# A change to a kernel

A Trainium2 kernel in raw Bass. Each change is traced through the code before it is run; then its result is given, and at the end why.

## The inputs

From the reference program:

~~~python
kernel_name = 'mk_prb_d2_jaxref_r8_61ae59'
~~~

The reference program's inputs, by name, type and shape:

~~~text
L0_attn_x: float32 [4, 512, 128]
L0_attn_down_w: float32 [128, 256]
L0_attn_down_b: float32 [256]
L0_attn_up_w: float32 [256, 128]
L0_attn_up_b: float32 [128]
L0_attn_wq: float32 [256, 256]
L0_attn_wk: float32 [256, 256]
L0_attn_wv: float32 [256, 256]
L0_attn_wo: float32 [256, 256]
L0_attn_W1: float32 [2, 128, 128]
L0_attn_b1: float32 [2, 1, 128]
L0_attn_ttt_ln_w: float32 [2, 128]
L0_attn_ttt_ln_b: float32 [2, 128]
L0_attn_lr_w: float32 [2, 1, 256]
L0_attn_lr_b: float32 [2]
L0_attn_tok_idx: float32 [16]
L0_attn_post_w: float32 [256]
L0_attn_post_b: float32 [256]
L0_attn_ln_w: float32 [256]
L0_attn_ln_b: float32 [256]
L0_ffn_cn_w1: float32 [128, 128]
L0_ffn_cn_b1: float32 [128]
L0_ffn_cn_w2: float32 [128, 64]
L0_ffn_cn_b2: float32 [64]
L0_ffn_cn_w3: float32 [64, 32]
L0_ffn_cn_b3: float32 [32]
L0_ffn_cn_w4: float32 [32, 1]
L0_ffn_cn_b4: float32 [1]
L0_ffn_gc_w1: float32 [128, 64]
L0_ffn_gc_b1: float32 [64]
L0_ffn_gc_w2: float32 [64, 32]
L0_ffn_gc_b2: float32 [32]
L0_ffn_gc_w3: float32 [32, 1]
L0_ffn_gc_b3: float32 [1]
L0_ffn_adaptive_range: float32 [1]
L1_attn_W_x: float32 [256, 128]
L1_attn_b_x: float32 [256]
L1_attn_W_g: float32 [256, 128]
L1_attn_b_g: float32 [256]
L1_attn_conv_w: float32 [256, 1, 3]
L1_attn_conv_b: float32 [256]
L1_attn_A_raw: float32 [256, 16]
L1_attn_B_ssm: float32 [256, 16]
L1_attn_C_ssm: float32 [256, 16]
L1_attn_W_dt: float32 [256, 128]
L1_attn_b_dt: float32 [256]
L1_attn_W_out: float32 [128, 256]
L1_attn_b_out: float32 [128]
L1_attn_ln_g: float32 [128]
L1_attn_ln_b: float32 [128]
L1_ffn_gate_w: float32 [128, 8]
L1_ffn_w1: float32 [8, 128, 64]
L1_ffn_b1: float32 [8, 64]
L1_ffn_w2: float32 [8, 64, 128]
L1_ffn_b2: float32 [8, 128]
~~~

## The kernel

This version passes the check below. Parts that the changes do not touch are left out, as marked.

~~~python
import math
from contextlib import ExitStack
import concourse.bass as bass
import numpy as np
from concourse import mybir
F32 = mybir.dt.float32
U32 = mybir.dt.uint32
ACT = mybir.ActivationFunctionType
ALU = mybir.AluOpType
AX = mybir.AxisListType.X
P = 128
B, L, D = 4, 512, 128
TOK = B * L
NT = TOK // P
TPB = L // P
H, F, K = 2, 128, 16
HD = H * F
STEPS = L // K
# ... lines 19 to 23 left out
NCH = L // TC
# ... lines 25 to 75 left out
def build(nc, a, const, out):
    ctx = ExitStack()
    with ctx, nc.allow_non_contiguous_dma(reason="bias columns and token regrouping"):
        at, ncol = constant_columns()
        taken = set()
        def unique(name):
            while name in taken:
                name += "_"
            taken.add(name)
# ... lines 85 to 98 left out
        region1 = sb("region1", [P, 2 * B * L])
# ... lines 100 to 146 left out
def layer0_in(nc, a, const, out, g):
# ... lines 148 to 150 left out
    with ExitStack() as c:
# ... lines 152 to 188 left out
        with ExitStack() as c1:
# ... lines 190 to 222 left out
            def scan_constants(ch, dve):
# ... lines 224 to 227 left out
                ch.link(nc.vector.tensor_tensor(m0.ti[:], con("inv")[:, 0:K], m0.tok[:], ALU.add))
# ... lines 229 to 234 left out
                ch.mark(nc.vector.tensor_reduce(m0.wmean[:], m0.w0[:], AX, ALU.add))
                dve.wait_ge(biases_read, 5)
                ch.mark(nc.vector.tensor_reduce(m0.bmean[:], m0.b1r[:], AX, ALU.add))
# ... lines 238 to 242 left out
                for h in range(H):
                    ch.mark(nc.vector.tensor_scalar(m0.w0c[:, h, :], m0.w0[:, h, :], m0.wmean[:, h:h + 1], None, ALU.subtract))
                ch.link(nc.vector.tensor_scalar(m0.bias0[:], m0.b1r[:], m0.bmean[:, 0:1], None, ALU.subtract))
                dve.sem_inc(biases_read, 1)
            with nc.Block() as block:
# ... lines 248 to 297 left out
                def _(dve):
# ... lines 299 to 313 left out
                    def turned_copy(b):
                        dve.wait_ge(xnT_mm, b + 1)
                        ch.mark(nc.vector.tensor_copy(xnT[:, b * L:(b + 1) * L], bank[4 + b][:, :]))
                        turned_at.append(ch.n)
                    for b in range(B):
# ... lines 319 to 321 left out
                        for i in range(b * TPB, (b + 1) * TPB):
                            nc.vector.tensor_scalar(xn[:, i, :], xt[:, i, :], mv[:, i, 0:1], rstd[:, i:i + 1],
                                                    ALU.subtract, ALU.mult).then_inc(xn_done, 1)
# ... lines 325 to 329 left out
                    for n in range(8):
                        t, m = divmod(n, 2)
                        dve.wait_ge(sig_done, n + 1)
                        if n == 2:
                            dve.wait_ge(proj_in, loads[proj_in])
                            for h in range(H):
                                nc.vector.tensor_tensor(w4[:, :, h, F:2 * F], w4[:, :, h, 0:F],
                                                        wv[:, :, h * F:h * F + F], ALU.subtract).then_inc(w4_done, 1)
                            nc.vector.tensor_scalar(lrb[:], lrb[:], 0.5, None, ALU.mult).then_inc(biases_read, 1)
                        nc.vector.scalar_tensor_tensor(out=hT[:, m, t * 512:(t + 1) * 512], in0=bank[n % 4][:, :],
                                                       scalar=down_b[:, m:m + 1], in1=sig[:, n % 2, :],
                                                       op0=ALU.add, op1=ALU.mult).then_inc(hT_done, 1)
                    ch.link(nc.vector.tensor_reduce(mean[:], xnT[:, :].rearrange("p (b l) -> p b l", b=B), AX, ALU.add))
                    nc.vector.tensor_scalar(mean[:], mean[:], 1.0 / L, None, ALU.mult).then_inc(mean_done, 1)
# ... lines 344 to 351 left out
                    nc.vector.tensor_tensor(up_bias[:], bank[4][0:D, HD:HD + 1], upb_raw[:], ALU.add).then_inc(biases_read, 1)
# ... lines 353 to 358 left out
                    nc.vector.tensor_scalar(alpha[:], alpha[:], arange[:, 0:1], 0.1, ALU.mult, ALU.add).then_inc(coefs_done, 1)
                    for cyc in range(CYC):
                        for b in range(B):
# ... lines 362 to 372 left out
                            if cyc + 1 < CYC:
                                ins = nc.vector.tensor_tensor(xs[cyc + 1][:, cols(b)], xs[cyc][:, cols(b)], move[:, b % 2, :], ALU.add)
                            else:
                                ins = nc.vector.scalar_tensor_tensor(out=ffnT[:, cols(b)], in0=xs[cyc][:, cols(b)],
                                                                     scalar=up_bias[:, 0:1], in1=move[:, b % 2, :],
                                                                     op0=ALU.add, op1=ALU.add)
                            ins.then_inc(upd, 1)
                @block.tensor
                def _(pe):
# ... lines 382 to 430 left out
                    for n in range(8):
                        t, m = divmod(n, 2)
# ... lines 433 to 501 left out
                def _(act):
                    left = units()
                    def rows_of(i, h):
# ... lines 505 to 509 left out
                        act.activation(stage[:, i % 2, h, 3 * F:RC], src[:, 3 * F:RC], ACT.Tanh, bias=lrb[:, h:h + 1],
                                       scale=0.5).then_inc(lr_done, 1)
                    def fill():
                        rows_of(*next(left))
                    def gelu(dst, src, bias, mm, count, done):
                        act.wait_ge(mm, count)
                        act.activation(dst, src, ACT.Gelu, bias=bias).then_inc(done, 1)
# ... lines 517 to 523 left out
                    def couple(cyc, b):
# ... lines 525 to 528 left out
                        act.activation(tanh[:, b, :], wide(b)[:, :], ACT.Tanh, bias=half_b4[:], scale=0.5).then_inc(layer_act[3], 1)
# ... lines 530 to 534 left out
                        act.activation(coup[:, b, :], tanh[:, b, :], ACT.Identity, bias=alpha[:, b:b + 1],
                                       scale=beta[:, 0:1]).then_inc(coupled, 1)
# ... lines 537 to 539 left out
                    for b in range(B):
                        act.wait_ge(stats_done, b + 1)
                        s = slice(b * TPB, (b + 1) * TPB)
                        act.activation(std[:, s], mv[:, s, 1], ACT.Sqrt, bias=con("eps5")).then_inc(std_done, 1)
                    act.wait_ge(down_in, loads[down_in])
                    act.wait_ge(proj_in, loads[proj_in])
                    for n in range(8):
# ... lines 547 to 549 left out
                        act.activation(sig[:, n % 2, :], bank[n % 4][:, :], ACT.Sigmoid,
                                       bias=down_b[:, n % 2:n % 2 + 1]).then_inc(sig_done, 1)
# ... lines 552 to 568 left out
                    act.activation(gf[:], bank[6][:, 0:B], ACT.Tanh, bias=half_gb3[:], scale=0.5).then_inc(gc_act, 1)
# ... lines 570 to 589 left out
                def _(pool):
# ... lines 591 to 596 left out
                    for cyc in range(CYC):
                        for b in range(B):
# ... lines 599 to 609 left out
                            nc.gpsimd.tensor_tensor(tws[cyc + 1][:, cols(b)], tws[cyc][:, cols(b)], turn[:, b % 2, :],
                                                    ALU.subtract).then_inc(turn_done, 1)
# ... lines 612 to 622 left out
def ttt(nc, a, g):
# ... lines 624 to 630 left out
    with ExitStack() as c:
# ... lines 632 to 658 left out
        with nc.Block() as block:
# ... lines 660 to 773 left out
            def _(act):
# ... lines 775 to 786 left out
                def z_deviation(s):
                    act.wait_ge(var_done, s + 1)
                    nc.scalar.activation(std[:], mv[:, 1:2], ACT.Sqrt, bias=con("eps6")).then_inc(std_done, 1)
                def zbar_deviation(t):
                    act.wait_ge(bvar_done, t + 1)
                    nc.scalar.activation(bstd[:], bmv[:, 1:2], ACT.Sqrt, bias=con("eps6")).then_inc(bstd_done, 1)
                def scaled(s):
                    act.wait_ge(rr_done, s + 1)
                    act.wait_ge(v_order, MARKS * s + GY)
                    nc.scalar.activation(gyr[:], gy[:], ACT.Copy, scale=rr[:, 0:1]).then_inc(gyr_done, 1)
# ... lines 797 to 822 left out
            def _(pool):
                def prep(s, p):
# ... lines 825 to 829 left out
                    nc.gpsimd.tensor_tensor(cc[:, p % 2, :], gd[:], ggb[:], ALU.add).then_inc(cc_done, 1)
                    wait(pool, ob_done, s - 3)
                    nc.gpsimd.tensor_tensor(xqb[:, p, :], rows[:, p, R2:3 * F], gbr[:], ALU.add).then_inc(xqb_done, 1)
# ... lines 833 to 835 left out
                def output(t, p):
                    pool.wait_ge(brs_done, t + 1)
                    pool.sem_inc(waited, 1)
                    nc.gpsimd.tensor_scalar(xh[:], raw[:, p % 2, :], bmv[:, 0:1], brs[:, 0:1], ALU.subtract,
# ... lines 840 to 846 left out
                    nc.gpsimd.tensor_tensor(ob[:, p % 2, :], xg[:], xqb[:, p, :], ALU.add).then_inc(ob_done, 1)
# ... lines 848 to 857 left out
            def _(dve):
                def plain():
                    dve.sem_inc(waited, 1)
                def query_mask(s, p, read):
# ... lines 862 to 864 left out
                    nc.vector.scalar_tensor_tensor(out=pm[:, p % 2, :], in0=prep_bank[:, R2:R2 + P], scalar=1.0,
                                                   in1=tim[:], op0=ALU.add, op1=ALU.mult).then_inc(mask_done, 1)
                def pair_mask(s, p):
                    dve.wait_ge(gram_mm, s + 2)
                    nc.vector.scalar_tensor_tensor(out=pair[:, p % 2, :], in0=prep_bank[:, R2 + P:R2 + 2 * P],
                                                   scalar=1.0, in1=blkt[:], op0=ALU.add, op1=ALU.mult).then_inc(pair_done, 1)
# ... lines 871 to 880 left out
                def gradient(s, p, zbar, left):
# ... lines 882 to 900 left out
                    mark(nc.vector.scalar_tensor_tensor(out=pz, in0=z, scalar=mean, in1=g2[:],
                                                        op0=ALU.subtract, op1=ALU.mult))
# ... lines 903 to 906 left out
                    nc.vector.tensor_scalar(rr[:], rows[:, p, 3 * F:RC], 1.0, r[:, 0:1], ALU.add, ALU.mult).then_inc(rr_done, 1)
                    dve.wait_ge(cc_done, s + 1)
                    gys = mark(nc.vector.scalar_tensor_tensor(out=gy[:], in0=pz, scalar=r[:, 0:1], in1=cc[:, p % 2, :],
                                                              op0=ALU.mult, op1=ALU.add))
# ... lines 911 to 914 left out
                    need(mark(nc.vector.scalar_tensor_tensor(out=junk[:], in0=z, scalar=mean, in1=gy[:],
                                                             op0=ALU.subtract, op1=ALU.mult, accum_out=es[:])))
# ... lines 917 to 921 left out
                    nc.vector.scalar_tensor_tensor(out=grad[:, p % 2, :], in0=z, scalar=sc[:, 0:1], in1=gyr[:],
                                                   op0=ALU.mult, op1=ALU.subtract).then_inc(grad_done, 1)
# ... lines 924 to 934 left out
def layer0_out(nc, a, g):
# ... lines 936 to 938 left out
    with ExitStack() as c:
# ... lines 940 to 949 left out
        on = lambda n, s: 0 <= n - s < NT
        with nc.Block() as block:
# ... lines 952 to 959 left out
            def _(dve):
# ... lines 961 to 963 left out
                for n in range(TURNS):
# ... lines 965 to 971 left out
                    for part, ks in enumerate(((0, 1), (2,))):
                        ks = [k for k in ks if on(n, norms[k][0])]
                        if part and ks:
                            nc.vector.tensor_tensor(xt[:, ix, :], xt[:, ix, :], bank[5 - p][:, 0:D], ALU.add).then_inc(stats, 1)
# ... lines 976 to 994 left out
                    if on(n, 6):
                        nc.vector.tensor_scalar(xn1[:, ix, :], xt[:, ix, :], mv[:, p, 2, 0:1], rs[:, p, 2:3],
                                                ALU.subtract, ALU.mult).then_inc(norm_done, 1)
            @block.scalar
            def _(act):
                for n in range(TURNS):
                    p = n % 2
                    def deviation(part, ks):
                        act.wait_ge(var_done, 2 * n + 1 + part)
                        nc.scalar.activation(std[:, p, ks], mv[:, p, ks, 1], ACT.Sqrt, bias=con("eps5")).then_inc(std_done, 1)
# ... lines 1005 to 1017 left out
                    if on(n, 0):
                        nc.scalar.activation(yn[:, p, :], at[:, tile(n), :], ACT.Identity, bias=shift[:, p, 0:1],
                                             scale=rs[:, p, 0:1]).then_inc(act_norms, 1)
                    if on(n, 3):
                        nc.scalar.activation(y2[:, p, :], bank[3 - p][:, 0:HD], ACT.Identity, bias=shift[:, p, 1:2],
                                             scale=rs[:, p, 1:2]).then_inc(act_norms, 1)
# ... lines 1024 to 1060 left out
class Layer1:
    def __init__(self, nc, sb, sem, ffnT, region1):
# ... lines 1063 to 1069 left out
        self.bx, self.bg, self.bd, self.cb = (sb(n, [P, 2]) for n in ("bx", "bg", "bd", "cb"))
        self.cw = sb("cw", [P, 2, 3])
# ... lines 1072 to 1079 left out
    def load(self, eng, a):
# ... lines 1081 to 1092 left out
        for dst, name in ((self.bx, "b_x"), (self.bg, "b_g"), (self.bd, "b_dt"), (self.cb, "conv_b")):
            get(dst[:], A(name).rearrange("(k p) -> p k", k=2))
        get(self.cw[:], A("conv_w").rearrange("(k p) o w -> p k (o w)", k=2))
        for dst, name in ((self.out_b, "b_out"), (self.lng, "ln_g"), (self.lnb, "ln_b")):
            get(dst[:], A(name).partition_broadcast(P))
        for dst, name in ((self.a_raw, "A_raw"), (self.b_ssm, "B_ssm"), (self.c_ssm, "C_ssm")):
            get(dst[:], A(name).rearrange("(k p) s -> p k s", k=2))
        eng.wait_ge(self.cleared, 1)
        for q in range(4):
            get(self.b2[32 * q:32 * q + 2, :], M("b2")[2 * q:2 * q + 2])
    def clear(self, nc):
        nc.gpsimd.memset(self.b2[:], 0.0).then_inc(self.cleared, 1)
        for v in (self.win, self.wst, self.d0, self.kpad):
            nc.gpsimd.memset(v[:], 0.0).then_inc(self.cleared, 1)
def layer1(nc, a, out, g):
    sb, sem, con, bank, m1 = g["sb"], g["sem"], g["con"], g["bank"], g["m1"]
    xt, xn1, xn1T, lna_d = g["xt"], g["xn1"], g["xn1T"], g["lna_d"]
    gT, win, wst, d0, kpad, wT, w_outT = m1.gT, m1.win, m1.wst, m1.d0, m1.kpad, m1.wT, m1.w_outT
    a_raw, b_ssm, c_ssm, cw, cb = m1.a_raw, m1.b_ssm, m1.c_ssm, m1.cw, m1.cb
    NBC = B * NCH
    NU = 2 * B
    with ExitStack() as c:
        uT = sb("uT", [P, 2, TOK], c=c)
        shift, mx, sm = sb("fshift", [P, NT], c=c), sb("mx", [P, NT], c=c), sb("sm", [P, NT], c=c)
        idx = sb("idx", [P, NT, 8], U32, c=c)
        he = sb("he", [P, 8, 512], c=c)
        region1 = m1.region1
        gate = region1[:, :].rearrange("p (n l) -> p n l", n=NU)
        v = region1[:, :].rearrange("p (j n) -> p j n", j=NG)
        yT = region1[:, :].rearrange("p (k t) -> p k t", k=2)
        region2 = sb("region2", [P, NU * L], c=c)
        ab = region2[:, :].rearrange("p (n l) -> p n l", n=NU)
        wtap = region2[:, 0:NG * P].rearrange("p (j c) -> p j c", j=NG)
        W = 2 * (L + 2)
        region3 = sb("region3", [P, W + 4 * L], c=c)
        ub = region3[:, 0:W].rearrange("p (n l) -> p n l", n=2)
        cv, df = (region3[:, W + 2 * L * i:W + 2 * L * (i + 1)].rearrange("p (n l) -> p n l", n=2) for i in range(2))
        lg, ex, top, idf = (he[:, 0, NT * 8 * i:NT * 8 * (i + 1)].rearrange("p (i e) -> p i e", e=8) for i in range(4))
        x2 = region3[:, 0:2 * TC * NG].rearrange("p (c j) -> p c j", j=NG)
        ex2 = region3[:, 2 * TC * NG:3 * TC * NG].rearrange("p (j r) -> p j r", j=NG)
        state_flat = uT[:, :, :].rearrange("p k t -> p (k t)")
        state = state_flat.rearrange("p (j b c) -> p j b c", j=NG, b=B)
        region4 = sb("region4", [P, NBC * NG], c=c)
        lnar = region4[:, 0:NG * NS].rearrange("p (j s) -> p j s", j=NG)
        kex = region4[:, NG * NS:NG * NS + 2 * TC * NS].rearrange("p (k t s) -> p k t s", k=2, t=TC)
        gt = region4[:, 0:NT * P].rearrange("p (i q e) -> p i q e", i=NT, q=4)
        ybuf = region4[:, :].rearrange("p (n j) -> p n j", n=NBC)
        z = win[:, 0:NT, :]
        zg = win[:, NT:2 * NT, :]
        rl = he[:, 7, :]
        dtr, dtl = sb("dtr", [P, 2, B], c=c), sb("dtl", [P, 2], c=c)
        dt, t1 = sb("dt", [P, 2], c=c), sb("t1", [P, 2, NS], c=c)
        asp, bsp, lna, cbs = (sb(n, [P, 2, NS], c=c) for n in ("asp", "bsp", "lna", "cbs"))
        lnac, cbc, a32 = sb("lnac", [P, NG], c=c), sb("cbc", [P, NG], c=c), sb("a32", [P, NG], c=c)
        st, mv = sb("fst", [P, NT, 6], c=c), sb("fmv", [P, NT, 2], c=c)
        std, rs = sm, mx
        S = lambda *names: tuple(sem(n, c) for n in names)
        gate_mm, mx_done, ex_done, gates_done, gt_mm, gT_done, moe_order = S(
# ... lines 1151 to 1158 stand in the diff
            "ssm_v", "lna_out", "lna_in", "lnac_done", "win_done", "a32_done", "d0_done")
        v_done, x2_done, ex2_stage, wst_done, taps = S(
            "v_done", "x2_done", "ex2_stage", "wst_done", "taps")
        in_mm, scanned, y_mm, y_cp, y_tr = S("in_mm", "scanned", "y_mm", "y_cp", "y_tr")
        pool_stage, o_mm, var_done, std_done, shift_done, zn_done, stored = S(
            "pool_stage", "o_mm", "fvar_done", "fstd_done", "fshift_done",
            "zn_done", "stored")
        sum_done = [sem(f"sum_done_{e}", c) for e in ("pool", "vector")]
        half = lambda k: slice(k * P, (k + 1) * P)
        row = lambda b: slice(b * L, (b + 1) * L)
        quad = lambda q: slice(32 * q, 32 * q + 32)
        own = lambda q, k: slice(32 * q + TC * k, 32 * q + TC * k + TC)
        GJ = 512 // NBC
        group = lambda m: slice(GJ * m, GJ * m + GJ)
        out_banks, down_banks = bank[0:4], (bank[0], bank[1], bank[0], bank[4])
        pick_bank = lambda t, q: bank[(6, 7, 2, 3)[q] if t < 3 else 6 + q % 2]
        def scale_add(nc, eng, m):
            ts = slice(4 * m, 4 * m + 4)
            tt = nc.gpsimd.tensor_tensor if m < 2 else nc.vector.tensor_tensor
            eng.wait_ge(zn_done, 4 * m + 4)
            mine = sum_done[m // 2]
            tt(zg[:, ts, :], z[:, ts, :], m1.lng[:, None, :].broadcast_to([P, 4, D]), ALU.mult).then_inc(mine, 1)
            eng.wait_ge(mine, 2 * (m % 2) + 1)
            eng.wait_ge(y_done, m + 1)
            tt(zg[:, ts, :], zg[:, ts, :], xt[:, ts, :], ALU.add).then_inc(mine, 1)
        with nc.Block() as block:
            @block.tensor
            def _(pe):
                def up(t, q):
                    n = 4 * t + q
                    tok = slice(t * 512, t * 512 + 512)
                    if n >= 2:
                        pe.wait_ge(he_done, n - 1)
                    else:
                        pe.wait_ge(relu_done, NU - 1 + n)
                    nc.tensor.matmul(bank[4 + n % 2][:, :], m1.w1[:, q, :], xn1T[:, tok], start=True, stop=True).then_inc(up_mm, 1)
                def picks(t, qs):
                    tok = slice(t * 512, t * 512 + 512)
                    pe.wait_ge(gT_done, 4)
                    pe.wait_ge(gate_done, NU)
                    if t:
                        pe.wait_ge(gated, 4 * t + (qs[0] if t == 3 else 0))
                    for q in qs:
                        two = slice(32 * q, 32 * q + 2)
                        nc.tensor.matmul(pick_bank(t, q)[:, :], con("pick")[two, :], gT[two, tok], start=True, stop=True).then_inc(pick_mm, 1)
                def down(t):
                    pe.wait_ge(gated, 4 * t + 4)
                    s, v = ((u_done, NU), (u_done, NU), (y_done, 1), (he_done, 16))[t]
                    pe.wait_ge(s, v)
                    for i in range(4):
                        dst = down_banks[t][:, i * P:(i + 1) * P]
                        nc.tensor.matmul(dst, gT[:, t * 512 + i * P:t * 512 + (i + 1) * P], m1.b2[:], start=True, stop=False)
                        for q in range(4):
# ... lines 1212 to 1233 left out
                def u_product(n):
                    b, k = divmod(n, 2)
                    if n >= 2:
                        pe.wait_ge(u_done, n - 1)
                    nc.tensor.matmul(bank[n % 2][:, :], wT[:, 0, half(k)], xn1T[:, row(b)], start=True, stop=True).then_inc(u_mm, 1)
                def gate_product(n):
                    b, k = divmod(n, 2)
                    if n >= 2:
                        pe.wait_ge(gate_done, n - 1)
                    nc.tensor.matmul(bank[2 + n % 2][:, :], wT[:, 1, half(k)], xn1T[:, row(b)], start=True, stop=True).then_inc(g_mm, 1)
                def dt_product(n):
                    b, k = divmod(n, 2)
                    if n >= 2:
                        pe.wait_ge(relu_done, n - 1)
                    nc.tensor.matmul(bank[4 + n % 2][:, :], wT[:, 2, half(k)], xn1T[:, row(b)], start=True, stop=True).then_inc(dt_mm, 1)
# ... lines 1249 to 1269 left out
                for n in range(4, NU):
# ... lines 1271 to 1277 left out
                for n in range(NU):
# ... lines 1279 to 1284 left out
                    if n == 3:
                        pe.wait_ge(gT_done, 1)
                        turn_gates(2)
                        pe.wait_ge(gT_done, 2)
                        turn_gates(3)
                    if n == 5:
                        u_product(5)
                u_product(6)
                up(0, 0)
                u_product(7)
                up(0, 1)
                picks(0, range(4))
                up(0, 2)
                up(0, 3)
                for t in (1, 2):
                    up(t, 0)
                    up(t, 1)
                    picks(t, range(4))
                    down(t - 1)
                    up(t, 2)
                    up(t, 3)
                down(2)
                pe.wait_ge(win_done, 8)
                pe.wait_ge(v_done, 2)
                pe.wait_ge(y_done, 3)
                for m in range(4):
                    chunk_in(m)
                up(3, 0)
                up(3, 1)
                picks(3, (0, 1))
                for m in range(4, 8):
                    chunk_in(m)
                pe.wait_ge(wst_done, 8)
                pe.wait_ge(taps, 4)
                for n in range(8):
                    chunk_out(n)
                pe.wait_ge(y_cp, 7)
                up(3, 2)
                pe.wait_ge(y_cp, 8)
                up(3, 3)
                picks(3, (2, 3))
                for m in range(4):
                    pe.wait_ge(y_tr, m + 1)
                    for k in range(2):
                        out_product(k, m)
                down(3)
            @block.scalar
            def _(act):
                def hidden(t, q):
                    n = 4 * t + q
                    act.wait_ge(up_mm, n + 1)
                    if t >= 2:
                        act.wait_ge(down_mm, t - 1)
                    nc.scalar.activation(he[:, n % 8, :], bank[4 + n % 2][:, :], ACT.Gelu, bias=m1.b1[:, q:q + 1]).then_inc(he_done, 1)
# ... lines 1339 to 1347 stand in the diff
                def result(n):
                    act.wait_ge(y_mm, n + 1)
                    if n == 0:
                        act.wait_ge(kex_stage, 4)
                    nc.scalar.activation(ybuf[:, :, group(n)].rearrange("p n j -> p j n"),
                                         bank[4 + n % 2][:, :].rearrange("p (j n) -> p j n", j=GJ), ACT.Copy).then_inc(y_cp, 1)
                act.wait_ge(a_stage, 1)
                nc.scalar.activation(asp[:], asp[:], ACT.Exp, scale=-1.0).then_inc(a_stage, 1)
                for n in range(4):
                    act.wait_ge(w_mm, n + 1)
                    dst = wT[:, n, :] if n < 3 else w_outT[:].rearrange("p k d -> p (k d)")
                    nc.scalar.activation(dst, bank[n][:, 0:HD], ACT.Copy).then_inc(w_done, 1)
                act.wait_ge(pads, 1)
                u_tile(0)
                u_tile(1)
                for n in range(NU):
                    act.wait_ge(g_mm, n + 1)
                    nc.scalar.activation(gate[:, n, :], bank[2 + n % 2][:, :], ACT.Sigmoid, bias=m1.bg[:, n % 2:n % 2 + 1]).then_inc(gate_done, 1)
                    if n == 3:
                        act.wait_ge(mx_done, 1)
                        nc.scalar.activation(ex, lg, ACT.Exp).then_inc(ex_done, 1)
                        u_tile(2)
                u_tile(3)
                for n in range(NU):
                    b, k = divmod(n, 2)
                    act.wait_ge(dt_mm, n + 1)
                    nc.scalar.activation(ab[:, n, :], bank[4 + n % 2][:, :], ACT.Abs, bias=m1.bd[:, k:k + 1]).then_inc(abs_done, 1)
                    if n:
                        act.wait_ge(relu_done, n)
                    nc.scalar.activation(rl, bank[4 + n % 2][:, :], ACT.Relu, bias=m1.bd[:, k:k + 1],
                                         accum_out=dtr[:, k, b:b + 1]).then_inc(relu_done, 1)
                    if n in (2, 5):
                        u_tile(4 + n // 5)
                u_tile(6)
                hidden(0, 0)
                hidden(0, 1)
                u_tile(7)
                hidden(0, 2)
                hidden(0, 3)
                act.wait_ge(abs_done, NU)
                nc.scalar.activation(ab, ab, ACT.Exp, scale=-1.0).then_inc(exp_done, 1)
                act.wait_ge(a_stage, 2)
                nc.scalar.activation(asp[:], asp[:], ACT.Ln, bias=1.0).then_inc(a_stage, 1)
                act.wait_ge(exp_done, 1)
                for k in range(2):
                    nc.scalar.activation(ab[:, k:NU:2, :], ab[:, k:NU:2, :], ACT.Ln, bias=1.0, accum_out=dtl[:, k:k + 1]).then_inc(ln_done, 1)
                act.wait_ge(lna_done, 1)
                nc.scalar.activation(t1[:], lna[:], ACT.Exp).then_inc(t1_done, 1)
                act.wait_ge(kex_stage, 2)
                nc.scalar.activation(kex, kex, ACT.Exp).then_inc(kex_stage, 1)
                for t in (1, 2):
                    for q in range(4):
                        hidden(t, q)
                act.wait_ge(lna_in, 128)
                act.wait_ge(m1.cleared, 5)
                for q in range(4):
                    for k in range(2):
                        nc.scalar.activation(win[quad(q), :, own(q, k)], lnar[quad(q), :, :], ACT.Exp,
                                             bias=con("shut")[quad(q), k:k + 1],
                                             scale=con("expo")[quad(q), :]).then_inc(win_done, 1)
# ... lines 1408 to 1410 left out
                nc.scalar.activation(a32[:], lnac[:], ACT.Exp, scale=float(TC)).then_inc(a32_done, 1)
# ... lines 1412 to 1418 left out
                for q in range(4):
                    nc.scalar.activation(wst[quad(q), :, own(q, 0)], ex2[quad(q), :, :], ACT.Identity,
                                         scale=con("head")[quad(q), 0:1]).then_inc(wst_done, 1)
                hidden(3, 0)
                hidden(3, 1)
                for n in range(8):
                    result(n)
                hidden(3, 2)
                hidden(3, 3)
                for m in range(4):
                    ts = slice(4 * m, 4 * m + 4)
                    act.wait_ge(var_done, m + 1)
                    nc.scalar.activation(std[:, ts], mv[:, ts, 1], ACT.Sqrt, bias=con("eps5")).then_inc(std_done, 1)
                    act.wait_ge(shift_done, m + 1)
                    for i in range(4 * m, 4 * m + 4):
                        nc.scalar.activation(z[:, i, :], z[:, i, :], ACT.Identity, bias=shift[:, i:i + 1], scale=rs[:, i:i + 1]).then_inc(zn_done, 1)
            @block.vector
            def _(dve):
                ch = Chain(dve, moe_order)
                wide = lambda x: x[:, :, None].broadcast_to([P, NT, NE])
                def gates():
                    logits = bank[7][:, 0:NT * NE].rearrange("p (i e) -> p i e", e=NE)
                    dve.wait_ge(gate_mm, 1)
                    ch.link(nc.vector.tensor_reduce(mx[:], logits, AX, ALU.max))
                    nc.vector.tensor_tensor(lg, logits, wide(mx[:, :]), ALU.subtract).then_inc(mx_done, 1)
                    dve.wait_ge(ex_done, 1)
                    ch.link(nc.vector.tensor_reduce(sm[:], ex, AX, ALU.add))
                    ch.link(nc.vector.reciprocal(sm[:], sm[:]))
                    ch.link(nc.vector.tensor_tensor(ex, ex, wide(sm[:, :]), ALU.mult))
                    for i in range(NT):
                        ch.mark(nc.vector.max(top[:, i, :], ex[:, i, :]))
                    dve.wait_ge(moe_order, ch.n)
                    for i in range(NT):
                        ch.mark(nc.vector.max_index(idx[:, i, :], top[:, i, :], ex[:, i, :]))
                    dve.wait_ge(moe_order, ch.n)
                    ch.link(nc.vector.tensor_copy(idf, idx[:]))
                    iota = con("iota8")[:, None, :].broadcast_to([P, NT, NE])
                    ch.mark(nc.vector.tensor_tensor(lg, iota, idf[:, :, 0:1].broadcast_to([P, NT, NE]), ALU.is_equal))
                    ch.mark(nc.vector.tensor_tensor(ex, iota, idf[:, :, 1:2].broadcast_to([P, NT, NE]), ALU.is_equal))
                    ch.link(nc.vector.tensor_tensor(sm[:], top[:, :, 0], top[:, :, 1], ALU.add))
                    ch.link(nc.vector.tensor_tensor(lg, ex, lg, ALU.add))
                    dve.wait_ge(pool_stage, 1)
                    nc.vector.tensor_tensor(gt[:, :, :, 0:2], lg.rearrange("p i (q e) -> p i q e", q=4),
                                            sm[:, :, None, None].broadcast_to([P, NT, 4, 2]), ALU.mult).then_inc(gates_done, 1)
                def gate_rows(k):
                    dve.wait_ge(gt_mm, k + 1)
                    nc.vector.tensor_copy(gT[:, k * 512:(k + 1) * 512], bank[6 + k % 2][:, :]).then_inc(gT_done, 1)
                def apply_gate(n):
                    dve.wait_ge(he_done, n + 1)
                    dve.wait_ge(pick_mm, n + 1)
                    nc.vector.tensor_tensor(he[:, n % 8, :], he[:, n % 8, :], pick_bank(n // 4, n % 4)[:, :], ALU.mult).then_inc(gated, 1)
                def add_experts(t):
                    dve.wait_ge(down_mm, t + 1)
                    dve.wait_ge(pool_stage, 2)
# ... lines 1473 to 1494 stand in the diff
                dve.wait_ge(m1.w_in, 16 * m1.loads)
                w(nc.vector.tensor_scalar(asp[:], a_raw[:], -1.0, None, ALU.mult))
# ... lines 1497 to 1515 stand in the diff
                    nc.vector.transpose(v[:, :, half_n].rearrange("p j n -> p n j"),
                                        uT[:, :, i * TOK // 2:(i + 1) * TOK // 2].rearrange("p k (n r) -> p n k r", r=TC)).then_inc(v_done, 1)
                w(nc.vector.tensor_reduce(dt[:], dtr[:], AX, ALU.add))
                dve.wait_ge(ln_done, 2)
                dve.wait_ge(a_stage, 3)
                sc.mark(nc.vector.tensor_tensor(asp[:], bsp[:], asp[:], ALU.add))
                w(nc.vector.tensor_tensor(dt[:], dt[:], dtl[:], ALU.add))
                sc.mark(nc.vector.tensor_scalar(asp[:], asp[:], -1.0, None, ALU.mult))
                w(nc.vector.tensor_scalar(dt[:], dt[:], 1.0 / TOK, 0.001, ALU.mult, ALU.max))
                w(nc.vector.tensor_scalar(dt[:], dt[:], 2.0, None, ALU.min))
                nc.vector.tensor_tensor(lna[:], asp[:], dt[:, :, None].broadcast_to([P, 2, NS]), ALU.mult).then_inc(lna_done, 1)
                dve.wait_ge(lna_done, 1)
                nc.vector.transpose(lnac[:], lna[:].rearrange("p k s -> p (k s)")).then_inc(lnac_done, 1)
                for k in range(2):
                    nc.vector.tensor_tensor(kex[:, k, :, :], lna[:, k, None, :].broadcast_to([P, TC, NS]),
                                            con("ramp0")[:, :, None].broadcast_to([P, TC, NS]), ALU.mult).then_inc(kex_stage, 1)
                w(nc.vector.tensor_scalar(asp[:], asp[:], 1e-6, None, ALU.add))
                w(nc.vector.reciprocal(asp[:], asp[:]))
                apply_gate(4)
                add_experts(0)
                dve.wait_ge(t1_done, 1)
                w(nc.vector.tensor_scalar(t1[:], t1[:], -1.0, None, ALU.add))
                w(nc.vector.tensor_tensor(t1[:], t1[:], asp[:], ALU.mult))
                w(nc.vector.tensor_tensor(t1[:], t1[:], b_ssm[:], ALU.mult))
                w(nc.vector.tensor_tensor(cbs[:], t1[:], c_ssm[:], ALU.mult))
                sc.mark(nc.vector.transpose(cbc[:], cbs[:].rearrange("p k s -> p (k s)")))
                apply_gate(5)
                dve.wait_ge(lnac_done, 1)
                nc.vector.tensor_tensor(ex2, lnac[:, :, None].broadcast_to([P, NG, TC]),
                                        con("ramp1")[:, None, :].broadcast_to([P, NG, TC]), ALU.mult).then_inc(ex2_stage, 1)
                apply_gate(6)
                dve.wait_ge(kex_stage, 3)
                for k in range(2):
                    w(nc.vector.tensor_tensor(kex[:, k, :, :], kex[:, k, :, :], cbs[:, k, None, :].broadcast_to([P, TC, NS]), ALU.mult))
                    apply_gate(7 + k)
                add_experts(1)
                dve.wait_ge(m1.cleared, 5)
                nc.vector.tensor_reduce(kpad[:, 0:4:3, TC:2 * TC], kex, AX, ALU.add).then_inc(kex_stage, 1)
                apply_gate(9)
                dve.wait_ge(kex_stage, 4)
                for k in range(2):
                    pad = kpad[:, 2 * k, :]
                    window = bass.AP(tensor=pad.tensor, offset=pad.offset + TC,
                                     ap=[list(pad.ap[0]), [1, TC], [2 * TC, 2], [-1, TC]])
                    nc.vector.transpose(x2[:, TC * k:TC * k + TC, :], window).then_inc(x2_done, 1)
                    apply_gate(10 + k)
                add_experts(2)
                dve.wait_ge(ex2_stage, 2)
                nc.vector.tensor_tensor(ex2, ex2, cbc[:, :, None].broadcast_to([P, NG, TC]), ALU.mult).then_inc(ex2_stage, 1)
                dve.wait_ge(ex2_stage, 3)
                dve.wait_ge(d0_done, 1)
                for m in range(8):
                    js = group(m)
                    dve.wait_ge(in_mm, m + 1)
                    n = 512 - (m == 7)
                    w(nc.vector.tensor_tensor_scan(state_flat[:, 512 * m + 1:512 * m + 1 + n],
                                                   d0[:, js, :, :].rearrange("p j b c -> p (j b c)")[:, 0:n],
                                                   bank[m % 4][:, 0:n], 0.0, ALU.mult, ALU.add))
                    nc.vector.memset(state[:, js, :, 0], 0.0).then_inc(scanned, 1)
                    if m < 4:
                        nc.vector.tensor_scalar(wst[quad(m), :, own(m, 1)], ex2[quad(m), :, :],
                                                con("head")[quad(m), 1:2], None, ALU.mult).then_inc(wst_done, 1)
                apply_gate(12)
                apply_gate(13)
                dve.wait_ge(y_cp, 8)
                for b in range(B):
                    nc.vector.transpose(yT[:, :, row(b)].rearrange("p k (n r) -> p n k r", r=TC),
                                        ybuf[:, b * NCH:(b + 1) * NCH, :]).then_inc(y_tr, 1)
                apply_gate(14)
                apply_gate(15)
                for m in range(5):
                    if m == 4:
                        add_experts(3)
                    if m < 4:
                        ts = slice(4 * m, 4 * m + 4)
                        dve.wait_ge(o_mm, m + 1)
                        if m == 0:
                            dve.wait_ge(pool_stage, 3)
                        w(nc.vector.tensor_tensor(z[:, ts, :].rearrange("p i d -> p (i d)"), out_banks[m][:, :],
                                                  xn1[:, ts, :].rearrange("p i d -> p (i d)"), ALU.add))
                        for i in range(4 * m, 4 * m + 4):
                            sc.mark(nc.vector.bn_stats(st[:, i, :], z[:, i, :]))
                        dve.wait_ge(v_order, sc.n)
                        for i in range(4 * m, 4 * m + 4):
                            ins = nc.vector.bn_aggr(mv[:, i, :], st[:, i, :])
                        ins.then_inc(var_done, 1)
                    if m:
                        ts = slice(4 * m - 4, 4 * m)
                        dve.wait_ge(std_done, m)
                        w(nc.vector.reciprocal(rs[:, ts], std[:, ts]))
                        w(nc.vector.tensor_tensor(shift[:, ts], mv[:, ts, 0], rs[:, ts], ALU.mult))
                        nc.vector.tensor_scalar(shift[:, ts], shift[:, ts], -1.0, None, ALU.mult).then_inc(shift_done, 1)
                for m in range(2, 4):
                    scale_add(nc, dve, m)
            @block.gpsimd
            def _(pool):
# ... lines 1612 to 1626 stand in the diff
                for m in range(2):
                    scale_add(nc, pool, m)
            @block.sync
            def _(sp):
                sp.wait_ge(lna_done, 1)
                sp.dma_start(lna_d.rearrange("(k p) s -> p k s", k=2), lna[:]).then_inc(lna_out, 16)
                sp.wait_ge(lna_out, 16)
                for q in range(4):
                    for k in range(2):
                        src = lna_d.rearrange("(k q j) s -> q k j s", k=2, q=4)[q, k]
                        sp.dma_start(lnar[own(q, k)], src.partition_broadcast(TC)).then_inc(lna_in, 16)
                for m in (0, 2, 1, 3):
                    sp.wait_ge(sum_done[m // 2], 2 * (m % 2) + 2)
                    sp.dma_start(out[m].rearrange("(n p) d -> p n d", p=P), zg[:, 4 * m:4 * m + 4, :]).then_inc(stored, 16)
                sp.wait_ge(stored, 64)
_OUT = ((B, L, D), "float32")
def kernel(**inputs):
    import concourse.bacc as bacc
    from concourse.bass_utils import run_bass_kernel_spmd
    nc = bacc.Bacc("TRN2", target_bir_lowering=False, num_devices=1)
    arrays, aps = {}, {}
    for name, v in inputs.items():
        v = np.ascontiguousarray(v)
        arrays[f"in_{name}"] = v
        aps[name] = nc.dram_tensor(f"in_{name}", v.shape, mybir.dt.from_np(v.dtype), kind="ExternalInput").ap()
    arrays["in_constants"] = constants()
    const = nc.dram_tensor("in_constants", arrays["in_constants"].shape, F32, kind="ExternalInput").ap()
    out = nc.dram_tensor("out_0", _OUT[0], F32, kind="ExternalOutput").ap()
    build(nc, aps, const, out)
    r = run_bass_kernel_spmd(nc, [arrays], core_ids=[0])
    return r.results[0]["out_0"]
~~~

## The check

Each version is built for the chip and then run in the instruction-level simulator with its race detector on. The run must end, and the outputs must be finite and agree with the reference within bounds. A version can fail by a data race, a semaphore race, a deadlock, NaN or inf, wrong values, a read of memory that it has not written, or a refusal by the build. The simulator fills memory that was never written with NaN and refuses most reads of bytes that still belong to an earlier tile.

## Change 1, to the kernel above

~~~diff
--- before.py
+++ after.py
@@ -1151,8 +1151,8 @@
             "gate_mm", "mx_done", "ex_done", "gates_done", "gt_mm", "gT_done", "moe_order")
         up_mm, pick_mm, he_done, gated, down_mm, y_done = S("e_up", "e_pick", "he_done", "gated", "e_down", "y_done")
         w_mm, w_done, pads, u_mm, g_mm, dt_mm = S("mix_tr", "mix_cp", "pads", "u_mm", "g_mm", "dt_mm")
-        u_done, gate_done, conv_done, diff_done, blend_in, uT_done = S(
-            "u_done", "gate_done", "conv_done", "diff_done", "blend_in", "uT_done")
+        u_done, gate_done, conv_done, diff_done, tap_done, uT_done = S(
+            "u_done", "gate_done", "conv_done", "diff_done", "tap_done", "uT_done")
         abs_done, relu_done, exp_done, ln_done = S("abs_done", "relu_done", "exp_done", "ln_done")
         a_stage, lna_done, t1_done, kex_stage = S("a_stage", "lna_done", "t1_done", "kex_stage")
         v_order, lna_out, lna_in, lnac_done, win_done, a32_done, d0_done = S(
@@ -1339,9 +1339,14 @@
                 def u_tile(n):
                     act.wait_ge(u_mm, n + 1)
                     if n >= 2:
-                        act.wait_ge(conv_done, 3 * (n - 1))
-                        act.wait_ge(diff_done, n - 1)
+                        act.wait_ge(conv_done, 2 * (n - 1))
+                        act.wait_ge(diff_done, 2 * n - 3)
                     nc.scalar.activation(ub[:, n % 2, 1:L + 1], bank[n % 2][:, :], ACT.Identity, bias=m1.bx[:, n % 2:n % 2 + 1]).then_inc(u_done, 1)
+                    act.wait_ge(u_done, n + 1)
+                    if n >= 2:
+                        act.wait_ge(uT_done, n - 1)
+                    nc.scalar.activation(cv[:, n % 2, :], ub[:, n % 2, 0:L], ACT.Identity, bias=cb[:, n % 2:n % 2 + 1],
+                                         scale=cw[:, n % 2, 0:1]).then_inc(tap_done, 1)
                 def tap_blocks(q):
                     nc.scalar.activation(wtap[quad(q), :, quad(q)], x2[quad(q), :, :].rearrange("p c j -> p j c"),
                                          ACT.Copy).then_inc(taps, 1)
@@ -1473,22 +1478,23 @@
                     rows = xt[:, 4 * t:4 * t + 4, :].rearrange("p i d -> p (i d)")
                     nc.vector.tensor_tensor(rows, rows, down_banks[t][:, :], ALU.add).then_inc(y_done, 1)
                 def conv(n):
-                    b, k = divmod(n, 2)
-                    p = n % 2
-                    dve.wait_ge(u_done, n + 1)
-                    if n >= 2:
-                        dve.wait_ge(uT_done, n - 1)
-                    nc.vector.tensor_scalar(cv[:, p, :], ub[:, p, 0:L], cw[:, k, 0:1], cb[:, k:k + 1], ALU.mult, ALU.add).then_inc(conv_done, 1)
-                    dve.wait_ge(conv_done, 3 * n + 1)
+                    k, p = n % 2, n % 2
+                    dve.wait_ge(tap_done, n + 1)
                     nc.vector.scalar_tensor_tensor(out=cv[:, p, :], in0=ub[:, p, 1:L + 1], scalar=cw[:, k, 1:2], in1=cv[:, p, :],
                                                    op0=ALU.mult, op1=ALU.add).then_inc(conv_done, 1)
-                    dve.wait_ge(conv_done, 3 * n + 2)
+                    dve.wait_ge(conv_done, 2 * n + 1)
                     nc.vector.scalar_tensor_tensor(out=cv[:, p, :], in0=ub[:, p, 2:L + 2], scalar=cw[:, k, 2:3], in1=cv[:, p, :],
                                                    op0=ALU.mult, op1=ALU.add).then_inc(conv_done, 1)
                 def blend(n):
                     b, k = divmod(n, 2)
-                    dve.wait_ge(blend_in, n + 1)
-                    nc.vector.tensor_tensor(uT[:, k, row(b)], cv[:, n % 2, :], df[:, n % 2, :], ALU.add).then_inc(uT_done, 1)
+                    p = n % 2
+                    dve.wait_ge(conv_done, 2 * n + 2)
+                    nc.vector.tensor_tensor(df[:, p, :], ub[:, p, 1:L + 1], cv[:, p, :], ALU.subtract).then_inc(diff_done, 1)
+                    dve.wait_ge(diff_done, 2 * n + 1)
+                    dve.wait_ge(gate_done, n + 1)
+                    nc.vector.tensor_tensor(df[:, p, :], df[:, p, :], gate[:, n, :], ALU.mult).then_inc(diff_done, 1)
+                    dve.wait_ge(diff_done, 2 * n + 2)
+                    nc.vector.tensor_tensor(uT[:, k, row(b)], cv[:, p, :], df[:, p, :], ALU.add).then_inc(uT_done, 1)
                 sc = Chain(dve, v_order)
                 w = sc.link
                 nc.vector.memset(ub, 0.0).then_inc(pads, 1)
@@ -1497,19 +1503,19 @@
                 nc.vector.tensor_tensor(asp[:], asp[:], a_raw[:], ALU.max).then_inc(a_stage, 1)
                 w(nc.vector.tensor_scalar(bsp[:], a_raw[:], 0.0, None, ALU.max))
                 conv(0)
+                blend(0)
                 conv(1)
+                blend(1)
                 gates()
-                blend(0)
                 for n in range(2, NU):
                     conv(n)
-                    blend(n - 1)
+                    blend(n)
                     if n in (2, 3):
                         gate_rows(2 * n - 4)
                         gate_rows(2 * n - 3)
                     if n >= 6:
                         apply_gate(2 * n - 12)
                         apply_gate(2 * n - 11)
-                blend(NU - 1)
                 dve.wait_ge(uT_done, NU)
                 for i in range(2):
                     half_n = slice(i * NBC // 2, (i + 1) * NBC // 2)
@@ -1612,15 +1618,6 @@
                 nc.gpsimd.memset(gt, 0.0).then_inc(pool_stage, 1)
                 pool.wait_ge(m1.w_in, 16 * m1.loads)
                 nc.gpsimd.tensor_tensor(xt[:], xt[:], m1.lnb[:, None, :].broadcast_to([P, NT, D]), ALU.add).then_inc(pool_stage, 1)
-                for n in range(NU):
-                    p = n % 2
-                    pool.wait_ge(conv_done, 3 * n + 3)
-                    if n >= 2:
-                        pool.wait_ge(uT_done, n - 1)
-                    nc.gpsimd.tensor_tensor(df[:, p, :], ub[:, p, 1:L + 1], cv[:, p, :], ALU.subtract).then_inc(diff_done, 1)
-                    pool.wait_ge(diff_done, n + 1)
-                    pool.wait_ge(gate_done, n + 1)
-                    nc.gpsimd.tensor_tensor(df[:, p, :], df[:, p, :], gate[:, n, :], ALU.mult).then_inc(blend_in, 1)
                 nc.gpsimd.tensor_tensor(xn1[:], xn1[:], m1.out_b[:, None, :].broadcast_to([P, NT, D]), ALU.add).then_inc(pool_stage, 1)
                 pool.wait_ge(ln_done, 2)
                 nc.gpsimd.memset(region2[:], 0.0).then_inc(pool_stage, 1)
~~~

### Trace

1. The hunks in order.
 - Semaphores: `blend_in` becomes `tap_done`. The count is unchanged.
 - ScalarE `u_tile(n)`: the waits become `conv_done >= 2(n-1)` and `diff_done >= 2n-3`. A second activation then writes `cv[:, n % 2, :]` from `ub[:, n % 2, 0:L]` with `cb` and `cw` tap 0, and increments `tap_done`.
 - VectorE `conv(n)`: the first tap is gone and two in-place steps on `cv` remain.
 - VectorE `blend(n)`: it now does the subtract into `df`, the multiply by `gate[:, n, :]`, and the add into `uT`.
 - VectorE order: each `blend(n)` directly follows `conv(n)`. Blends 0 and 1 come before `gates()`.
 - GpSimd: the eight-trip loop is removed, so the `xn1 + out_b` add and the `region2` memset are reached earlier.

2. Do the new operands have writers before ScalarE reads them? `cb` and `cw` are filled in `Layer1.load` through `get`. ScalarE has no wait on `w_in` in the printed part, but its first line is `act.wait_ge(a_stage, 1)`. That increment sits on the `asp` max, which VectorE issues after `dve.wait_ge(m1.w_in, 16 * m1.loads)`, so the loads are ordered before it. Column 0 of `ub` comes from `memset(ub, 0.0)` with `pads`, and `act.wait_ge(pads, 1)` precedes `u_tile(0)`.

3. Is the new activation legal? The input is [P, 512] in SBUF and so is the output; the bias is [P, 1] and `cw[:, k, 0:1]` is [P, 1]. The Trainium skill's ScalarE page gives `func(scale * in + bias)` with per-partition pointer operands, so the result is `cw0 * ub + cb`, the removed `tensor_scalar` up to rounding. The channel half is `n % 2`, the old `k`.

4. Does the tap read fresh `ub`? The page on the Vector engine (Trainium skill) measures stale same-engine reads of a ScalarE output with no semaphore. Here `act.wait_ge(u_done, n + 1)` stands between the two activations. For n = 0 it waits for 1, the first increment; for n = 7 it waits for 8.

5. Counts of `conv_done`, now two per tile.
 - n = 0: the first step makes it 1. The second waits for 2*0+1 = 1 and makes it 2. Blend waits for 2.
 - n = 4: it enters at 8. The second step waits for 9 and blend waits for 10.
 - n = 7: it enters at 14, with waits of 15 and 16.

 `u_tile(n)` needs conv(n-2) complete, which is 2(n-2)+2 = 2(n-1). For n = 2 that is 2 and for n = 7 it is 12, both as written.

6. Counts of `diff_done`, also two per tile. The subtract of tile m brings it to 2m+1 and the multiply to 2m+2. Overwriting `ub` slot n % 2 needs the subtract of n-2, which is 2n-3. For n = 2 that is 1 and for n = 7 it is 11. The multiply does not read `ub`, so the odd value is enough. All increments come from VectorE, and each is waited for before the next is issued, so a wait cannot be met by another increment.

7. Could `cv` be overwritten while still in use? Tap n writes slot n % 2, whose last users are the subtract and add of blend(n-2). The line `act.wait_ge(uT_done, n - 1)` demands that add; for n = 2 it waits for 1, which is blend(0)'s increment. The subtract completed before it through the `diff_done` waits. In the other direction, conv(n) starts with `dve.wait_ge(tap_done, n + 1)`.

8. Could `df` be overwritten early? The subtract of n writes `df` slot p, and blend(n-2)'s add reads it. In `conv`, VectorE no longer waits on `uT_done` directly. Still, tap n passed `uT_done >= n-1` before incrementing `tap_done` to n+1, and VectorE waits for that. The ordering reaches it through ScalarE.

9. The multiply reads `gate[:, n, :]` after `gate_done >= n+1`. Those bytes are `region1`, later written as `v` by transposes behind `dve.wait_ge(uT_done, NU)`. The later region3 views `x2` and `ex2` are written by VectorE after the same wait, so taps and blends are over by then.

10. Deadlock, first part. VectorE meets `gate_done >= 1` and `>= 2` before `gates()`. ScalarE's order is u_tile 0, u_tile 1, gates 0 to 3, and only then `mx_done`. So gates 0 and 1 need `g_mm` 1 and 2 and nothing from VectorE's `gates()`. Some PE issue lines (1249 to 1269) are left out. But the unchanged exp already needed gates 0 to 3 before `ex_done`, so those products cannot depend on a completed `gates()`. Then u_tile(2) needs `conv_done` 2, `diff_done` 1 and `uT_done` 1, all produced before `gates()`.

11. Deadlock, middle. u_tile(3) needs blend(1), issued before `gates()`. u_tile(4), after relu 2, needs blend(2), which sits before `gate_rows(0)` and needs `gate_done` 3. u_tile(5) needs blend(3), which sits after `gate_rows(0)` and `(1)`. The old u_tile(5) needed `conv_done` 12, conv(3), behind the same two calls. Blend(3) adds only `gate_done` 4, already reached.

12. Deadlock, end. u_tile(6) needs blend(4), after `gate_rows(2)` and `(3)`. PE's n == 3 turn waits only for `gT_done` 1 and 2, from rows 0 and 1. u_tile(7) needs blend(5), before any `apply_gate`. `apply_gate(0)` and `(1)` need `he_done` 1 and 2 and `pick_mm`. ScalarE issues hidden(0,0) and hidden(0,1) before u_tile(7), and PE issues up(0,1) after u_product(7), whose wait is `u_done` 6, so no demand returns to conv(7). Then conv(7) takes `tap_done` 8, and `apply_gate(2)` and `(3)` follow with hidden(0,2) and (0,3) behind u_tile(7). No cycle appears.

13. PSUM. The tap touches SBUF only. `u_done` still sits on the activation that reads `bank[n % 2]`, so `u_product` and `down(0)` keep their meaning.

14. GpSimd. `pool_stage` still goes 1, 2, 3, 4 in the same order. The `region2` memset keeps `pool.wait_ge(ln_done, 2)`, which covers every `ab` user. The `xn1` add now runs early. The only printed reader of `xn1` in this block is the `z` add behind `pool_stage` 3. Products use `xn1T`, taken from `g`. The lines that turn `xn1` are left out, and no printed layer1 line does so.

15. Leftovers. No printed line uses `blend_in` any longer, and `conv_done` and `diff_done` have no other printed waiter. The removed `b` in `conv` is unused there. The blend's VectorE operands all start at partition 0, so the two-quadrant hazard is absent.

16. Weighing. Every recount matches and no cycle was found. The riskiest new access is ScalarE's write of `cv` against VectorE's reads from tile n-2, closed by `act.wait_ge(uT_done, n - 1)`. What remains is the earlier `xn1` add against unseen PE lines, and unseen PE order. The forecast is a pass.

Verdict before the run: it passes the check (chance of passing: 90 in 100).

### Result

The version passed the check. It also gave the right result on a Trainium2 chip.

## Why change 1 passed

A near version failed with a semaphore race:

~~~text
SemaphoreRace: Activation (I-4416) increments semaphore 216:conv_done from 3 to 4 and is not ordered after DVE (I-4643)'s wait for it >= 2, which can be met by DVE (I-4641) (incremented it to 2) and also by this update: on hardware the wait may pass after either.
~~~

From that version to this one (the hunks that bear on the fault; 3 others are left out):

~~~diff
--- before.py
+++ after.py
@@ -1347,5 +1347,5 @@
                         act.wait_ge(uT_done, n - 1)
                     nc.scalar.activation(cv[:, n % 2, :], ub[:, n % 2, 0:L], ACT.Identity, bias=cb[:, n % 2:n % 2 + 1],
-                                         scale=cw[:, n % 2, 0:1]).then_inc(conv_done, 1)
+                                         scale=cw[:, n % 2, 0:1]).then_inc(tap_done, 1)
                 def tap_blocks(q):
                     nc.scalar.activation(wtap[quad(q), :, quad(q)], x2[quad(q), :, :].rearrange("p c j -> p j c"),
@@ -1480,8 +1480,8 @@
                 def conv(n):
                     k, p = n % 2, n % 2
-                    dve.wait_ge(conv_done, 3 * n + 1)
+                    dve.wait_ge(tap_done, n + 1)
                     nc.vector.scalar_tensor_tensor(out=cv[:, p, :], in0=ub[:, p, 1:L + 1], scalar=cw[:, k, 1:2], in1=cv[:, p, :],
                                                    op0=ALU.mult, op1=ALU.add).then_inc(conv_done, 1)
-                    dve.wait_ge(conv_done, 3 * n + 2)
+                    dve.wait_ge(conv_done, 2 * n + 1)
                     nc.vector.scalar_tensor_tensor(out=cv[:, p, :], in0=ub[:, p, 2:L + 2], scalar=cw[:, k, 2:3], in1=cv[:, p, :],
                                                    op0=ALU.mult, op1=ALU.add).then_inc(conv_done, 1)
~~~

The easiest break is a counter that both ScalarE and VectorE raise while ScalarE runs a tile ahead. The two taps for n = 0 and 1 have no wait on VectorE's `conv` or `blend` steps, because the waits on `conv_done`, `diff_done` and `uT_done` stand under `if n >= 2`.

In the near version the tap raised `conv_done`, and `conv` waited for `3 * n + 2`, so tile 0 waited for 2. The message names a VectorE increment to 2 (I-4641) and an Activation increment from 3 to 4 (I-4416) that could also meet that wait. Tap 1 could thus supply the 2 before VectorE's first accumulate on tile 0 had landed, and the next in-place step could read stale `cv`.

Here the tap ends in `.then_inc(tap_done, 1)` and `conv` begins with `dve.wait_ge(tap_done, n + 1)`. Only ScalarE raises `tap_done`; only VectorE raises `conv_done`, twice a tile, waited for at 2n+1 and 2n+2. An early tap can no longer meet a VectorE wait on `conv_done`.

The deciding rule, that no increment ordered neither after a wait nor after the increments the wait counted may be able to meet it, is the one behind the message. The Vector engine skill page adds why the wait is needed: same-engine read-after-write without a semaphore was measured stale. Reuse of `cv` is kept by `act.wait_ge(uT_done, n - 1)`.

The trace in hindsight. Steps 5 to 8 decided it: recounts, slot reuse and the `tap_done` ordering all hold. One gap: step 5 recounts `conv_done` but never says that a single engine raises it; step 6 states this only for `diff_done` ("All increments come from VectorE"), although a `conv_done` shared with the tap was the near version's fault. Steps 10 and 14 rested on left-out PE lines (order of the `g_mm` products, readers of `xn1`). The pass settles both doubts in the simulator, and the chip gave the right result in its run.

To carry over. When one step of a chain moves to another engine, check that each semaphore the chain waits on is raised only by compute instructions of one engine, or that every increment a wait did not count is ordered after that wait or after the increments it counted, above all on the first trips where the reuse waits are skipped.
